# A change to a kernel

A Trainium2 kernel in raw Bass. Each change is traced through the code before it is run; then its result is given, and at the end why.

## The inputs

From the reference program:

~~~python
kernel_name = 'mk_vit_tower_d1_tok_img768_r4_e8acd8'
~~~

The reference program's inputs, by name, type and shape:

~~~text
x: float32 [64, 3, 224, 224]
L0_tok_freq_weight_h: float32 [16]
L0_tok_freq_weight_w: float32 [9]
L0_tok_proj_w: float32 [192, 432]
L0_tok_proj_b: float32 [192]
L0_tok_cls_token: float32 [1, 1, 192]
L0_tok_position_embeddings: float32 [1, 197, 192]
L0_attn_A_re: float32 [192, 64]
L0_attn_A_im: float32 [192, 64]
L0_attn_B_mat: float32 [192, 64]
L0_attn_C_mat: float32 [192, 64]
L0_attn_delta: float32 [192]
L0_ffn_router_w: float32 [192, 8]
L0_ffn_w_gate: float32 [8, 192, 192]
L0_ffn_w_up: float32 [8, 192, 192]
L0_ffn_w_down: float32 [8, 192, 192]
L0_ffn_ws_gate: float32 [192, 768]
L0_ffn_ws_up: float32 [192, 768]
L0_ffn_ws_down: float32 [768, 192]
L0_ffn_sg_w: float32 [192, 1]
L0_ffn_sg_b: float32 [1]
~~~

## The kernel

This version passes the check below. Parts that the changes do not touch are left out, as marked.

~~~python
from contextlib import ExitStack
import numpy as np
import concourse.bass as bass
from concourse import mybir
F32 = mybir.dt.float32
F16 = mybir.dt.float16
U32 = mybir.dt.uint32
ALU = mybir.AluOpType
ACT = mybir.ActivationFunctionType
B, C, IMG, P = 64, 3, 224, 16
SIDE = IMG // P
NPATCH = SIDE * SIDE
HALF = NPATCH // 2
SEQ = NPATCH + 1
D = 192
DH = D // 2
KH, KW = P, P // 2 + 1
NFREQ = KH * KW
FCH = NFREQ // 2
NST = 64
E, HE, HS = 8, 192, 768
EPS = 1e-5
SCALE = 16.0
GI = 4
NG = B // GI
# ... lines 26 to 31 left out
QG, RQ = 4, 32
KA, KB = 15, 14
KL = KA * KB
CG = 8
NCG = D // CG
TC = NPATCH
DQ = DH // 2
SKIP = KL - SEQ
RW = SKIP + 1 + HALF + TC
AREA = max(12 * GT, NPATCH * DQ)
NEARLY = AREA // (CG * TC)
NTOK = B * SEQ
# ... lines 44 to 53 left out
W_EXPERT = 4 * HE + 2 * D
# ... lines 55 to 63 left out
OWN = 8
SPARE = HELD // NT * NT
# ... lines 66 to 74 left out
def pixel_fold():
    pairs, selfs = [], []
    for r in range(P):
        for s in range(P):
# ... lines 79 to 81 left out
            elif (r, s) < q:
                pairs.append(((r, s), q))
    first = [p for p, _ in pairs] + selfs[:2]
    second = [q for _, q in pairs] + selfs[:2]
    return first, second, len(pairs), selfs[2:]
def dft_constants():
    first, _, npairs, rest = pixel_fold()
# ... lines 89 to 92 left out
    fa = np.stack([col(p) * (1.0 if n < npairs else 0.5) for n, p in enumerate(first)], 1)
    fx = np.zeros((NFREQ, C, ROWS))
    for c in range(C):
        for rep in range(3):
            for k, p in enumerate(rest):
                for j in range(QG):
                    fx[:, c, RQ * j + rep * 6 + c * 2 + k] = col(p)
    fa = fa.reshape(2, FCH, ROWS).transpose(1, 0, 2)
    fx = fx.reshape(2, FCH, C, ROWS).transpose(1, 0, 2, 3)
# ... lines 102 to 112 left out
def pixel_slots(area, spare):
    held = AREA // GT
    at = [area[:, n * GT:(n + 1) * GT] for n in range(held)]
    at += [spare[:, n * GT:(n + 1) * GT] for n in range(2 * NSLOT - held)]
    return at[0::2], at[1::2]
def load_pixels(sp, io, x_in, xa, xb, g, c):
    n = C * g + c
    for dst, src in ((xa, "xa"), (xb, "xb")):
        sp.dma_start(dst[n % NSLOT], io[src][g, :, c]).then_inc(x_in[n % NSLOT], 16)
def pieces_of(region, shapes):
    views, at = [], 0
    for shape in shapes:
        size = int(np.prod(shape))
        flat = region[:, at:at + size]
        if len(shape) == 2:
            flat = flat.rearrange("p (a d) -> p a d", a=shape[0])
        elif len(shape) == 3:
            flat = flat.rearrange("p (k a d) -> p k a d", k=shape[0], a=shape[1])
        views.append(flat)
        at += size
    assert at <= region.shape[1]
# ... lines 134 to 147 stand in the diff
        def sem(name):
            return ctx.enter_context(nc.semaphore(name))
        free = [u[:, k, b:b + B // 4].rearrange("p b d -> p (b d)") for k in range(2) for b in (B // 2, 3 * B // 4)]
        ssm, v, p, q, t1, t2, t4, t8, t14, ta, tb, pos = pieces_of(
            free[0], ((5, DH), (2, DH), (2, DH), (4, DH)) + ((2, DH),) * 7 + ((2, D),))
        zqd, = pieces_of(free[1], ((2, DH, KB),))
        zq = zqd.rearrange("p k d b -> p k b d")[:, :, ::-1]
        sr, si, cl = pieces_of(free[2], ((2, KA // 2, DH),) * 2 + ((2, D),))
# ... lines 156 to 162 left out
        w_of = sb("w_of", [ROWS, QG, D], F16)
        signs = sb("signs", [ROWS, 2 + QG])
        kf = sb("kf", [CG * KA, NCG, CG * KB])
        zero = sb("zero", [DH, RW - KL])
        hc = sb("hc", [3, D])
        cst = sb("cst", [3, 6])
        cmv = sb("cmv", [3, 2])
        cve = sb("cve", [3, 1])
        crs = sb("crs", [3, 1])
        uc = sb("uc", [3, D])
# ... lines 173 to 178 stand in the diff
        add_h, add_l = (x[0:HALF, GT:GT + D].bitcast(F16) for x in weights["stage"])
        add = sb("add", [HALF, 2, D])
        at = 2 * NSLOT * GT - AREA
        size = GI * 2 * D
        h = [spare[0:HALF, at + i * size:at + (i + 1) * size].rearrange("p (m k d) -> p m k d", m=GI, k=2)
             for i in range(NH)]
        st = sb("st", [HALF, GI * 2, 6])
        mv = [sb(f"e_mv{i}", [HALF, GI * 2, 2]) for i in range(NH)]
        mhalf = sb("mhalf", [HALF, GI * 2, 1])
        ve = [sb(f"e_ve{i}", [HALF, GI * 2, 1]) for i in range(NH)]
        nm = [sb(f"e_nm{i}", [HALF, GI * 2, 1]) for i in range(NH)]
        rs = [sb(f"e_rs{i}", [HALF, GI * 2, 1]) for i in range(NH)]
        nb = [sb(f"e_nb{i}", [HALF, GI * 2, 1]) for i in range(NH)]
        ident = consts["ident"]
# ... lines 193 to 203 stand in the diff
        KG, NK = 8, NCG // GI
        block = ctx.enter_context(nc.Block())
        @block.sync
        def _(sp):
            def load_rest(m):
                sp.dma_start(xe[m % 2][:], io["xe"][m]).then_inc(e_in[m % 2], 16)
            def taps_rows(first, last, done):
                sp.wait_ge(s["kf_ready"], -(-last // GI))
                for i in range(CG):
# ... lines 213 to 229 stand in the diff
                    load_rest(g // QG)
                if g == KG + NK:
                    taps_rows(0, ready, "taps_out")
                for c in range(C):
                    n = C * g + c
                    if n >= NSLOT:
                        if c == 0:
# ... lines 237 to 254 stand in the diff
            act.dma_start(cl[0:3], io["cls"][:]).then_inc(s["loaded_c"], 16)
            act.dma_start(signs[:], io["signs"][:]).then_inc(s["loaded_c"], 16)
            act.dma_start(consts["ident"][:], io["ident"][:]).then_inc(s["loaded_c"], 16)
            act.dma_start(add[:], io["pos"][0]).then_inc(s["loaded_c"], 16)
            act.dma_start(pos[0:HALF], io["pos"][1]).then_inc(s["loaded_c"], 16)
            def taps_first():
                with nc.allow_non_contiguous_dma(reason="one tap of each channel"):
                    for n in range(2):
                        for q in range(2):
                            rows = taps[n * DH:(n + 1) * DH, KL - 1].rearrange("(g q c) -> q g c", q=2, c=CG // 2)
                            dst = k0[:, n * DH + q * DQ:n * DH + (q + 1) * DQ]
                            act.dma_start(dst.rearrange("p (g c) -> p g c", c=CG // 2),
                                         rows[q:q + 1]).then_inc(s["k0_in"], 16)
            def rest_high(m):
                act.wait_ge(e_in[m % 2], 16 * (m // 2 + 1))
                if m >= 1:
                    act.wait_ge(s["es_ready"], m)
                nc.scalar.copy(eh[:], xe[m % 2]).then_inc(s["eh_ready"], 1)
            def evict(g):
# ... lines 274 to 276 left out
                if g >= NH:
                    act.wait_ge(s[f"h_out{i}"], 32 * (g // NH))
                    act.wait_ge(s["u_ready"], g - NH + 1)
                    act.wait_ge(s["stats_ready"], g - NH + 1)
                for m in range(GI - by_act(g), GI):
                    act.wait_ge(s["tokens_ready"], GI * g + m + 1)
                    nc.scalar.mul(h[i][:, m].rearrange("p k d -> p (k d)"), ps[0:HALF, GI * (g % 2) + m, 0:2 * D],
                                  1.0 / SCALE).then_inc(s["h_act"], 1)
            def store(g):
# ... lines 286 to 288 left out
                rows = resid.rearrange("(b l) d -> b l d", l=SEQ)[GI * g:GI * (g + 1), 1:SEQ]
                for k in range(2):
                    act.dma_start(rows[:, k * HALF:(k + 1) * HALF].rearrange("b l d -> l b d"),
                                  h[g % NH][:, :, k]).then_inc(s[f"h_out{g % NH}"], 16)
            def normal(g):
                act.wait_ge(s["nb_ready"], g + 1)
                if g == NG // 2:
                    act.wait_ge(s["powers_ready"], 1)
                if g == 3 * NG // 4:
                    act.wait_ge(s["tokens_ready"], GI * (KG + NK))
                for n in range(2 * GI if g < NG - 1 else GI):
                    last = nc.scalar.activation(u[0:HALF, n % 2, GI * g + n // 2], h[g % NH][:, n // 2, n % 2],
                                                ACT.Identity, bias=nb[g % NH][:, n], scale=rs[g % NH][:, n])
                last.then_inc(s["u_ready"], 1)
            def taps_out_of(r):
                for name, count in all_evictions(KG + r):
                    if count:
                        act.wait_ge(s[name], count)
                nc.scalar.copy(kf[:, r * GI:(r + 1) * GI], psk[(KG + r) % 2]).then_inc(s["kf_ready"], 1)
            act.wait_ge(s["loaded_c"], 80)
            act.wait_ge(s["wps_ready"], 1)
            nc.scalar.copy(w32[:].rearrange("p (i c) e -> p i (c e)", i=2), psw).then_inc(s["w_ready"], 1)
            act.wait_ge(s["w_ready"], 1)
            nc.scalar.copy(w_16[:], w32[:, C]).then_inc(s["w_ready"], 1)
            rest_high(0)
            act.wait_ge(s["add_ready"], 2)
            for j in range(QG):
                last = nc.scalar.mul(w_of[:, j], w_x[:], signs[:, 2 + j:3 + j])
            last.then_inc(s["w_ready"], 1)
            for step in range(NG + 3):
                if 0 < step < NG and step % QG == 0:
                    rest_high(step // QG)
                if 0 <= step - 3 < NG:
                    normal(step - 3)
                if 0 <= step - 1 < NG:
                    evict(step - 1)
                if 0 <= step - 2 - KG < NK:
                    taps_out_of(step - 2 - KG)
                if 0 <= step - 2 < NG:
                    store(step - 2)
                if step == NG + 1:
                    act.wait_ge(s["taps_rest"], 16 * CG)
                    taps_first()
                if step >= NG:
                    for name in (("w_r", "tri"), ("iota", "sgb"), ("ids", "ctab"))[step - NG]:
                        act.dma_start(consts[name][:], io[name][:]).then_inc(consts["in"], 16)
            act.wait_ge(s["uc_ready"], 2)
            for c in range(4):
                act.dma_start(mixed[c].rearrange("(b l) d -> l b d", l=SEQ)[0:1],
                              yc[0:1, c * DQ:(c + 1) * DQ].unsqueeze(1).to_broadcast([1, B, DQ])
                              ).then_inc(row_out, 16)
            for i in range(NH):
                act.wait_ge(s[f"h_out{i}"], 32 * len(range(i, NG, NH)))
        @block.gpsimd
        def _(pool):
            def rstd(g):
                i = g % NH
                pool.wait_ge(s["ve_ready"], g + 1)
                if g >= NH:
                    pool.wait_ge(s["u_ready"], g - NH + 1)
# ... lines 349 to 363 stand in the diff
            for c in range(C):
                for k in range(2):
                    nc.tensor.matmul(psw[:, c // 2, (c % 2) * D:(c % 2 + 1) * D], fa[0:FCH, k, :], pws[0:FCH, k, c, :],
                                     start=(k == 0), stop=(k == 1))
            for c in range(C):
                for k in range(2):
                    last = nc.tensor.matmul(psw[:, 1, D:2 * D], fx[0:FCH, k, c, :], pws[0:FCH, k, c, :],
                                            start=(c == 0 and k == 0), stop=(c == C - 1 and k == 1))
            last.then_inc(s["wps_ready"], 1)
            def tap_products(g, m):
                half, n = divmod((g - KG) * GI + m, NCG // 2)
                part = slice(half * NST, (half + 1) * NST)
                ch = slice(n * CG, (n + 1) * CG)
                for k in range(2):
                    last = nc.tensor.matmul(psk[g % 2][:, m], zpd[part, k, ch].rearrange("n d a -> n (d a)"),
                                            zqd[part, k, ch].rearrange("n d b -> n (d b)"),
                                            start=(k == 0), stop=(k == 1))
                return last
            for g in range(NG):
                i, j, e = g % 2, g % QG, g // QG
                if g == 0:
                    pe.wait_ge(s["w_ready"], 2)
                    pe.wait_ge(s["add_ready"], 1)
                pe.wait_ge(s["folded"], C * g + C)
                for m in range(GI):
# ... lines 389 to 392 left out
                    if m == 0 and KG <= g - 2 < KG + NK:
                        pe.wait_ge(s["kf_ready"], g - 1 - KG)
                    plain = m < GI - by_act(g)
                    if not plain:
                        for part in (add_h, add_l):
                            nc.tensor.matmul(ps[0:HALF, bank, 0:2 * D], consts["ident"][0:HALF, 0:HALF], part[:],
                                             start=(part is add_h), stop=False, skip_group_check=True)
                    for k in range(2):
                        out = ps[0:HALF, bank, k * D:(k + 1) * D]
                        t = slice((2 * m + k) * HALF, (2 * m + k + 1) * HALF)
# ... lines 403 to 405 left out
                        if j == 0 and m == 0 and k == 0:
                            pe.wait_ge(s["es_ready"], e + 1)
                            if g == 0:
                                pe.wait_ge(s["w_ready"], 3)
                        last = nc.tensor.matmul(out, es[e % 2][:, t], w_of[:, j], start=False, stop=True,
                                                skip_group_check=True)
                    if KG <= g < KG + NK:
                        if m == 0 and g == KG:
# ... lines 414 to 417 left out
        def _(dve):
# ... lines 419 to 514 left out
            def low_rows(m):
                dve.wait_ge(s["eh_ready"], m + 1)
                if m >= 2:
                    dve.wait_ge(s["tokens_ready"], GI * QG * (m - 1))
                nc.vector.scalar_tensor_tensor(out=es[m % 2], in0=eh[:], scalar=signs[:, 1:2],
                                               in1=xe[m % 2][:], op0=ALU.mult, op1=ALU.add).then_inc(s["es_ready"], 1)
            def finish(g):
                i = g % NH
                if g >= NH and by_act(g) < GI:
                    dve.wait_ge(s[f"h_out{i}"], 32 * (g // NH))
                    dve.wait_ge(s["u_ready"], g - NH + 1)
                for m in range(GI - by_act(g)):
                    dve.wait_ge(s["tokens_ready"], GI * g + m + 1)
                    nc.vector.scalar_tensor_tensor(
                        out=h[i][:, m].rearrange("p k d -> p (k d)"), in0=ps[0:HALF, GI * (g % 2) + m, 0:2 * D],
# ... lines 530 to 540 left out
                if g >= NH:
                    dve.wait_ge(s["nb_ready"], g - NH + 1)
                for n in range(2 * GI):
                    last = nc.vector.bn_aggr(mv[i][:, n], st[:, n])
                last.then_inc(s["mv_ready"], 1)
                dve.wait_ge(s["mv_ready"], g + 1)
                nc.vector.tensor_scalar(nm[i][:], mv[i][:, :, 0:1], -1.0, None, ALU.mult)
                nc.vector.tensor_scalar(ve[i][:], mv[i][:, :, 1:2], EPS, None, ALU.add).then_inc(s["ve_ready"], 1)
            dve.wait_ge(s["loaded_a"], 16)
            tt(v[:, 0], are, dl, ALU.mult)
            tt(v[:, 1], aim, dl, ALU.mult)
            step(nc.vector.tensor_scalar(v, v, 1.0 / 16, None, ALU.mult))
# ... lines 553 to 559 stand in the diff
                                    fw[0:FCH].unsqueeze(2).unsqueeze(3).to_broadcast([FCH, 2, C, D]),
                                    ALU.mult).then_inc(s["pws_ready"], 1)
            dve.wait_ge(s["loaded_c"], 80)
            tt(hc[:], cl[0:3, 0], cl[0:3, 1], ALU.add)
            step(nc.vector.bn_stats(cst[:], hc[:]))
            nc.vector.bn_aggr(cmv[:], cst[:]).then_inc(s["cmv_ready"], 1)
            tt(add[:], add[:], pos[0:HALF], ALU.add)
            both_halves = add[:].rearrange("p k d -> p (k d)")
# ... lines 568 to 570 left out
            dve.sem_inc(s["add_ready"], 1)
# ... lines 572 to 574 left out
            dve.wait_ge(s["w_ready"], 2)
            nc.vector.scalar_tensor_tensor(out=w_x[:], in0=w_16[:], scalar=signs[:, 0:1], in1=w32[:, C],
                                           op0=ALU.mult, op1=ALU.add).then_inc(s["add_ready"], 1)
# ... lines 578 to 583 left out
            for at in range(NG + 2):
                if 0 < at < NG:
                    fold(at)
                    if at % QG == 0:
                        low_rows(at // QG)
# ... lines 589 to 591 left out
            g = NG - 1
            dve.wait_ge(s["nb_ready"], NG)
            for n in range(GI, 2 * GI):
                last = nc.vector.tensor_scalar(u[0:HALF, n % 2, GI * g + n // 2], h[g % NH][:, n // 2, n % 2],
                                               rs[g % NH][:, n], nb[g % NH][:, n], ALU.mult, ALU.add)
            last.then_inc(s["u_ready"], 1)
            dve.wait_ge(s["k0_in"], 64)
            dve.wait_ge(s["uc_ready"], 1)
            nc.vector.scalar_tensor_tensor(out=yc[:], in0=k0[:], scalar=1.0 / SCALE, in1=uc[0:1, :],
                                           op0=ALU.mult, op1=ALU.mult).then_inc(s["uc_ready"], 1)
def store_mixed(queue, y, mixed, n, done, first, last):
# ... lines 603 to 609 stand in the diff
        def sem(name):
            return ctx.enter_context(nc.semaphore(name))
# ... lines 612 to 618 stand in the diff
        t_in = [sem(f"t_in{i}") for i in range(NTAP)]
        conv0, conv1, y0, y1 = (sem(n) for n in ("conv0", "conv1", "y0", "y1"))
        block = ctx.enter_context(nc.Block())
        def channel(n, q, c):
            return n // HG * DH + q * DQ + n % HG * CQ + c
        @block.sync
# ... lines 625 to 633 stand in the diff
                sp.wait_ge(conv1, n - NEARLY + 1)
                load(n)
            for n in range(HG + NTAP, NCG):
                sp.wait_ge(conv1, n - NTAP + 1)
                load(n)
            for n in range(2):
                load_weights(sp, io, weights, n)
            sp.wait_ge(row_out, 16 * 4)
        @block.tensor
        def _(pe):
            for n in range(NCG):
                if n < HG:
                    tile = early[n % NEARLY]
                    pe.wait_ge(early_in[n % NEARLY], 32 * (n // NEARLY + 1))
                else:
                    tile = t[n % NTAP]
                    pe.wait_ge(t_in[n % NTAP], 32 * ((n - HG) // NTAP + 1))
                for bank, (done, used) in enumerate(((conv0, y0), (conv1, y1))):
                    if n >= 2:
                        pe.wait_ge(used, n - 1)
                    for c in range(2 * bank, 2 * bank + 2):
# ... lines 655 to 666 stand in the diff
            at = n % HG * CQ + 2 * bank
            return y[n // HG][:, :, at:at + 2].rearrange("p l c -> p c l")
        def sums(n, bank):
            return ps[:, 2 * (n % 2) + bank, 0:2 * TC].rearrange("p (c l) -> p c l", c=2)
        @block.scalar
        def _(act):
            for n in range(NCG):
                if n == HG:
                    act.wait_ge(y0, HG)
                    act.wait_ge(y1, HG)
                    store_mixed(act, y[0], mixed, 0, block_stored, 0, FIRST_IMAGES)
                act.wait_ge(conv0, n + 1)
                nc.scalar.mul(out_view(n, 0), sums(n, 0), 1.0 / SCALE).then_inc(y0, 1)
            act.wait_ge(y0, NCG)
            act.wait_ge(y1, NCG)
            store_mixed(act, y[1], mixed, 1, block_stored, 0, BLOCK_IMAGES)
            store_mixed(act, y[1], mixed, 1, y_stored, BLOCK_IMAGES, FIRST_IMAGES)
        @block.vector
        def _(dve):
            for n in range(NCG):
# ... lines 687 to 691 left out
def load_weights(queue, io, weights, n):
    at, width = weight_pieces()[n]
    queue.dma_start(weights["stage"][n % 2][:, 0:width], io["w_all"][:, at:at + width]).then_inc(weights["in"][n % 2], 16)
def load_constants(nc, io, ctx):
    def sb(name, shape, dt=F32):
        return ctx.enter_context(nc.sbuf_tensor(name, shape, dt))
    k = {"w_r": sb("wrf", [128, 2, E + 1]),
# ... lines 699 to 704 left out
         "in": ctx.enter_context(nc.semaphore("const_in"))}
    return k
def feed_forward(nc, io, spare, area, block_stored, y_stored, weights, resid, mixed, routed, parts, out, consts):
    with ExitStack() as ctx:
        t = {"w": [ctx.enter_context(nc.sbuf_tensor(f"ffn_w_{n}", [128, W_COLS], F16)) for n in ("hi", "lo")],
             "ident": consts["ident"],
             "units": ctx.enter_context(nc.sbuf_tensor("units", [128, 2, NU], U32)),
             "expert": ctx.enter_context(nc.sbuf_tensor("expert", [128, NU], F32)),
             "pairs": ctx.enter_context(nc.sbuf_tensor("pairs", [128, 1], U32)),
             "xt": [ctx.enter_context(nc.sbuf_tensor(f"xt{i}", [128, 3, BT], F16)) for i in range(XR)],
             "alpha": [ctx.enter_context(nc.sbuf_tensor(f"alpha{i}", [128, NT], F32)) for i in range(XR)],
             "sums": [ctx.enter_context(nc.sbuf_tensor("sums", [128, OWN, D], F32))[:]]
             + [x[:, 0:HELD * D].rearrange("p (t d) -> p t d", d=D) for x in (spare, area)]}
        shared_expert(nc, io, t, spare, area, block_stored, y_stored, weights, resid, mixed, routed, out, consts)
        routed_experts(nc, t, weights, routed, parts)
        finish(nc, t, weights, parts, out)
# ... lines 721 to 728 left out
def sums_of(t, b, nt):
    n = b * NT
    part = 0 if n < OWN else 1 if n < OWN + SPARE else 2
    at = n - (0, OWN, OWN + SPARE)[part]
    return t["sums"][part][:, at:at + nt]
def shared_expert(nc, io, t, spare, area, block_stored, y_stored, weights, resid, mixed, routed, out, consts):
    with ExitStack() as ctx:
        def sb(name, shape, dt=F32):
            return ctx.enter_context(nc.sbuf_tensor(name, shape, dt))
        def sem(name):
            return ctx.enter_context(nc.semaphore(name))
# ... lines 740 to 743 left out
        wrf, tri, ids, ctab = (consts[n] for n in ("w_r", "tri", "ids", "ctab"))
# ... lines 745 to 750 left out
        iota, sgb = consts["iota"], consts["sgb"]
        mhalf = sb("mhalf2", [128, NT, 1])
        eps = sb("eps2", [128, NT, 1])
        pieces = weight_pieces()
        stage = weights["stage"]
        staged = weights["in"]
# ... lines 757 to 773 left out
        fill = stage[0][:, 0:NT * RX // 2].bitcast(U32).rearrange("p (t d) -> p t d", t=NT)
# ... lines 775 to 782 left out
        both = sb("both", [128, NT, E])
# ... lines 784 to 793 left out
        over = stage[0][:, table_at:table_at + E * NBLK].rearrange("p (e b) -> p e b", e=E)
        units = sb("units_of", [128, E])
        table_at += E * NBLK
        starts = stage[0][:, table_at:table_at + (E + 1) * E].rearrange("p (a e) -> p a e", e=E)
        start = sb("start", [128, E + 1])
        jump = sb("jump", [128, E + 1])
        ge, gj = (stage[1][:, i * NU * (E + 1):(i + 1) * NU * (E + 1)].rearrange("p (u e) -> p u e", u=NU)
# ... lines 801 to 811 left out
        psx = ctx.enter_context(nc.psum_tensor("psx", [128, 2, 512], F32))
        pso = ctx.enter_context(nc.psum_tensor("pso", [128, 2, 512], F32))
        px16 = [psx[:, i].bitcast(F16) for i in range(2)]
        names = ("spare_out", "area_out", "oh_ready", "rank_ps", "ranks_read", "slots_ready", "last_block",
                 "sent0", "sent1", "sent2", "carried", "table", "fill_clear", "fill_ready", "base_ready", "fillers", "stage_hi", "stage_lo", "wrf_hi", "wr_ready", "memsets",
                 "rows_in0", "rows_in1", "h2_ready", "stats_ready", "mv_ready", "nm_ready", "ve_ready", "rs_ready", "nb_ready", "xn_ready",
# ... lines 818 to 833 left out
        def rows(dram, b, nt):
            at = b * BT if nt == NT else SHIFT
            return dram[bass.ds(at, nt * 128)].rearrange("(t p) d -> p t d", p=128)
        @block.sync
        def _(sp):
            def load(b, q, nt):
                sp.dma_start(hin[q][:, 0:nt], rows(resid, b, nt)).then_inc(s[f"rows_in{q}"], 16)
                for c in range(4):
                    sp.dma_start(yin[q][:, 0:nt, c * DQ:(c + 1) * DQ],
                                 rows(mixed[c], b, nt)).then_inc(s[f"rows_in{q}"], 16)
            def stage_in(n):
                if n >= 2:
                    sp.wait_ge(s["stage_lo"], n - 1)
                load_weights(sp, io, weights, n)
            sp.wait_ge(block_stored, 64)
# ... lines 849 to 851 left out
            sp.wait_ge(y_stored, 32)
            load(1, 1, NT)
            def store_rest(n, x, done, first, last):
                y = x[:, 0:NPATCH * DQ].rearrange("p (l d) -> p l d", l=NPATCH)
                store_mixed(sp, y, mixed, n, s[done], first, last)
            cut = (FIRST_IMAGES + B) // 2
            store_rest(0, spare, "spare_out", FIRST_IMAGES, B)
            for b in range(NBLK - 2):
# ... lines 860 to 864 left out
                if b == 1:
                    store_rest(1, area, "area_out", FIRST_IMAGES, cut)
                if b == 2:
                    store_rest(1, area, "area_out", cut, B)
# ... lines 869 to 877 left out
            for e in range(E):
                at = nc.sync.value_load(base_u[0:1, e:e + 1], min_val=e * CAP, max_val=e * CAP + NTOK)
                sp.dma_start(routed[bass.ds(at, UNIT)].rearrange("(t p) d -> p t d", p=128),
# ... lines 881 to 883 left out
        def _(pe):
# ... lines 885 to 894 left out
            def router(b, nt):
                pe.wait_ge(s["xt_0"], b + 1)
                pe.wait_ge(s["xt_a"], b + 1)
                for t in range(nt):
                    o = psx[:, 1, 256 + 16 * t:256 + 16 * t + E + 1]
                    ts = slice(t * 128, (t + 1) * 128)
# ... lines 901 to 913 left out
            def up(c):
# ... lines 915 to 917 left out
                for k, (ps, done) in enumerate(((psg, "g_ps"), (psu, "u_ps"))):
                    cols = slice(m * 128, (m + 1) * 128)
# ... lines 920 to 924 left out
            def down(c):
                b, m = divmod(c, NSH)
                pe.wait_ge(s["hl_ready"], c + 1)
                for t in range(NT):
# ... lines 929 to 931 left out
                    ts = slice(t * 128, (t + 1) * 128)
# ... lines 933 to 938 left out
            pe.wait_ge(consts["in"], 96)
# ... lines 940 to 962 left out
        def _(act):
            act.wait_ge(consts["in"], 96)
# ... lines 965 to 967 left out
            def normal(b, nt):
                act.wait_ge(s["nb_ready"], b + 1)
# ... lines 970 to 1003 left out
            def stage_high(n):
                at, width = pieces[n]
                act.wait_ge(staged[n % 2], 16 * (n // 2 + 1))
                nc.scalar.mul(w[0][:, at:at + width], stage[n % 2][:, 0:width], SCALE).then_inc(s["stage_hi"], 1)
# ... lines 1008 to 1032 left out
        def _(pool):
            nc.gpsimd.memset(mhalf[:], -0.5).then_inc(s["memsets"], 1)
# ... lines 1035 to 1038 left out
            def rstd(b, nt):
# ... lines 1040 to 1044 left out
                nc.gpsimd.tensor_tensor(rs[:, 0:nt], ve[:, 0:nt], mhalf[:, 0:nt], ALU.pow).then_inc(s["rs_ready"], 1)
                pool.wait_ge(s["rs_ready"], b + 1)
                pool.wait_ge(s["nm_ready"], b + 1)
                nc.gpsimd.tensor_tensor(nb[:, 0:nt], nm[:, 0:nt], rs[:, 0:nt], ALU.mult).then_inc(s["nb_ready"], 1)
# ... lines 1049 to 1089 left out
        def _(dve):
            dve.wait_ge(s["memsets"], 4)
            dve.wait_ge(consts["in"], 96)
            dve.wait_ge(s["wrf_hi"], 2)
            nc.vector.tensor_tensor(wr[1][:], wrf[:], wr[0][:], ALU.subtract).then_inc(s["wr_ready"], 1)
            def add(b, q, nt):
                dve.wait_ge(s[f"rows_in{q}"], 40 * (b - q) + 80)
                if b * NT >= OWN:
                    early = b * NT < OWN + SPARE
                    dve.wait_ge(s["spare_out" if early else "area_out"], 32 if early else 64)
# ... lines 1100 to 1107 left out
                if b:
                    dve.wait_ge(s["nb_ready"], b)
# ... lines 1110 to 1117 left out
            def logits(b, q, nt):
                dve.wait_ge(s["lg_ps"], b + 1)
                src = psx[:, 1, 256:256 + 16 * nt].rearrange("p (t e) -> p t e", e=16)[:, :, 0:E + 1]
# ... lines 1121 to 1215 left out
                step(nc.vector.tensor_copy(t["pairs"][:], pairf[:]))
# ... lines 1217 to 1282 left out
def routed_experts(nc, t, weights, routed, parts):
    with ExitStack() as ctx:
        def sb(name, shape, dt=F32):
            return ctx.enter_context(nc.sbuf_tensor("unit_" + name, shape, dt))
# ... lines 1287 to 1309 left out
        psx = ctx.enter_context(nc.psum_tensor("u_turn", [128, 2, 512], F32))
        pso = ctx.enter_context(nc.psum_tensor("u_out", [128, 2, 512], F32))
        px16 = [psx[:, i].bitcast(F16) for i in range(2)]
        names = ("x_in0", "x_in1", "xt_ps", "xt_d", "xt_a", "words_ready", "parts_ready", "meta", "g_ps", "u_ps", "c_ps", "sg0_ready",
                 "sg1_ready", "h0_ready", "h1_ready", "h0h_ready", "h0l_ready", "h1h_ready", "h1l_ready", "down",
                 "y_a", "y_d", "sent0", "sent1", "turn", "begun", "const_ready")
        s = {name: ctx.enter_context(nc.semaphore("r_" + name)) for name in names}
        block = ctx.enter_context(nc.Block())
        def pairs(eng):
            return eng.value_load(t["pairs"][0:1, 0:1], min_val=MIN_UNITS // 2 - 1,
# ... lines 1320 to 1326 left out
        def table(eng, row, i):
            lo, hi = ((0, XROWS - UNIT), (W_SHARED, W_SHARED + (E - 1) * W_EXPERT))[row]
            return eng.value_load(t["units"][0:1, row, bass.ds(i, 1)], min_val=lo, max_val=hi)
# ... lines 1330 to 1333 left out
        def _(sp):
            n = pairs(nc.sync)
            def load(i, q):
# ... lines 1337 to 1339 left out
                sp.dma_start(xu[q][:], routed[bass.ds(at, UNIT)].rearrange("(t p) d -> p t d", p=128)
# ... lines 1341 to 1344 left out
        def _(pe):
            n = pairs(nc.tensor)
# ... lines 1347 to 1357 left out
            def up(i, q):
# ... lines 1359 to 1364 left out
                for k, (ps, done) in enumerate(((psg, "g_ps"), (psu, "u_ps"), (psc, "c_ps"))):
                    a, b = k * 128, 2 * HE + k * 128
                    prods = ((0, a, 0), (1, a, 0), (0, a, 2), (0, b, 1), (1, b, 1))
                    for m, (part, off, c) in enumerate(prods):
                        last = nc.tensor.matmul(ps[:], w[part][:, bass.ds(col + off, 128)], xt[q][:, c],
                                                start=(m == 0), stop=(m == 4))
                    last.then_inc(s[done], 1)
            def down(i, q):
# ... lines 1373 to 1380 left out
                for k in range(NT):
                    o = pso[:, k // 2, (k % 2) * D:(k % 2 + 1) * D]
                    for m, (h, part, off) in enumerate(prods):
                        last = nc.tensor.matmul(o, h[q][:, k * 128:(k + 1) * 128],
                                                w[part][:, bass.ds(col + off, D)],
# ... lines 1386 to 1396 left out
        def _(act):
            n = pairs(nc.scalar)
            S = slice(128 - H1, 128)
# ... lines 1400 to 1428 left out
        def _(pool):
            n = pairs(nc.gpsimd)
            def send(i, q):
# ... lines 1432 to 1436 left out
                for k in range(NT):
                    nc.gpsimd.indirect_dma_start(
                        out=parts[:, :], out_offset=bass.IndirectOffsetOnAxis(ap=token[q][:, k:k + 1], axis=0),
                        in_=y[q][:, k, :], in_offset=None, bounds_check=2 * NTOK - 1,
                        oob_is_err=False).then_inc(s[f"sent{q}"], 16)
            nc.gpsimd.memset(const[:], 0.0).then_inc(s["const_ready"], 1)
            nc.gpsimd.memset(span[:], float(NTOK)).then_inc(s["const_ready"], 1)
            pool.wait_ge(s["const_ready"], 2)
# ... lines 1445 to 1452 left out
        def _(dve):
            n = pairs(nc.vector)
            S = slice(128 - H1, 128)
            def keep_words(i, q):
                dve.wait_ge(s[f"x_in{q}"], 8 * (i - q) + 16)
                nc.vector.tensor_copy(words[:, bass.ds(i * NT, NT)], xu[q][:, :, XW // 2:RX // 2]
                                      ).then_inc(s["words_ready"], 1)
            def meta(i, q):
                dve.wait_ge(s["words_ready"], i + 1)
                word = words[:, bass.ds(i * NT, NT)]
                first = word[:, :, 1:2].bitcast(F32)
                expert = t["expert"][:, bass.ds(i, 1)]
                nc.vector.scalar_tensor_tensor(out=shift[:].unsqueeze(2), in0=first, scalar=expert,
                                               in1=span[:].unsqueeze(2), op0=ALU.is_equal,
                                               op1=ALU.mult).then_inc(s["parts_ready"], 1)
                nc.vector.scalar_tensor_tensor(out=gate1[:].unsqueeze(2), in0=first, scalar=expert,
# ... lines 1469 to 1489 left out
            dve.wait_ge(s["const_ready"], 2)
# ... lines 1491 to 1512 left out
def finish(nc, t, weights, parts, out):
    with ExitStack() as ctx:
        def sb(name, shape, dt=F32):
            return ctx.enter_context(nc.sbuf_tensor("end_" + name, shape, dt))
        def sem(name):
            return ctx.enter_context(nc.semaphore("e_" + name))
# ... lines 1519 to 1521 left out
        y = [sb(f"part{i}", [128, 2, NT, D]) for i in range(RING)]
        sg = [weights["stage"][0][:, i * BT:(i + 1) * BT] for i in range(2)]
        hf = [weights["stage"][1][:, i * BT:(i + 1) * BT] for i in range(2)]
# ... lines 1525 to 1541 left out
        def _(sp):
# ... lines 1543 to 1554 left out
            for b in range(NBLK):
# ... lines 1556 to 1558 left out
                for k in range(2):
                    at = k * NTOK + start(b)
                    sp.dma_start(y[b % RING][:, k, 0:nt], parts[at:at + nt * 128].rearrange("(t p) d -> p t d", p=128)
# ... lines 1562 to 1566 left out
        def _(pe):
            def up(c):
# ... lines 1569 to 1571 left out
                for k, (ps, done) in enumerate(((psg, g_ps), (psu, u_ps))):
                    cols = slice(m * 128, (m + 1) * 128)
# ... lines 1574 to 1620 left out
        def _(dve):
# ... lines 1622 to 1655 left out
                if c % NSH == 1 and c > NSH:
                    token_out(NOW + c // NSH - 1)
                elif c >= 2:
                    combine(done)
                    done += 1
            low(CHUNKS - 1)
            token_out(NBLK - 1)
            for b in range(done, NBLK):
# ... lines 1664 to 1669 stand in the diff
    parts = nc.dram_tensor("parts", (2 * NTOK, D), F32, kind="Internal").ap()
    with ExitStack() as outer:
        y_stored = outer.enter_context(nc.semaphore("y_stored"))
        area = outer.enter_context(nc.sbuf_tensor("area", [128, AREA], F32))
        spare = outer.enter_context(nc.sbuf_tensor("spare", [128, NPATCH * DQ], F32))
        consts = load_constants(nc, io, outer)
        weights = {"stage": [outer.enter_context(nc.sbuf_tensor(f"stage{i}", [128, W_EXPERT], F32)) for i in range(2)],
                   "in": [outer.enter_context(nc.semaphore(f"stage_in{i}")) for i in range(2)]}
        block_stored = outer.enter_context(nc.semaphore("block_stored"))
        row_out = outer.enter_context(nc.semaphore("row_out"))
        early_in = [outer.enter_context(nc.semaphore(f"early_in{i}")) for i in range(NEARLY)]
# ... lines 1681 to 1688 stand in the diff
    signs = np.zeros((ROWS, 2 + QG), np.float32)
    for j in range(QG):
        signs[RQ * j + 6:RQ * j + 12, 0] = -1.0
        signs[RQ * j + 12:RQ * j + 18, 1] = -1.0
        signs[RQ * j:RQ * j + NX, 2 + j] = 1.0
    iota = np.broadcast_to(np.arange(E, dtype=np.float32), (128, NT, E))
    slot = np.arange(NT)[None] * 128 + np.arange(128)[:, None]
# ... lines 1696 to 1702 left out
    fields, at = {}, 0
# ... lines 1704 to 1718 left out
    for name, (at, width) in fields.items():
        t[:, at:at + width] = values[name]
    return t
def layout(inputs):
    g = {k.replace("L0_", ""): np.asarray(v) for k, v in inputs.items()}
    first, second, _, rest = pixel_fold()
    x = g["x"].reshape(B, C, SIDE, P, SIDE, P).transpose(1, 3, 5, 0, 2, 4).reshape(C, P * P, NG, GT)
    def pick(pix):
        return x[:, [r * P + s for r, s in pix]]
    a = {"xa": pick(first).transpose(2, 1, 0, 3), "xb": pick(second).transpose(2, 1, 0, 3)}
    rest = pick(rest).transpose(2, 0, 1, 3).reshape(NG, 2 * C, GT)
    a["xe"] = np.zeros((NG // QG, QG, RQ, GT), np.float32)
    a["xe"][:, :, 0:NX] = np.tile(rest, (1, 3, 1)).reshape(NG // QG, QG, NX, GT)
    a["xe"] = a["xe"].reshape(NG // QG, ROWS, GT)
    a["pw"] = g["tok_proj_w"].T.reshape(C, 2, FCH, D).transpose(2, 1, 0, 3)
    wh = np.repeat(g["tok_freq_weight_h"], KW).reshape(2, FCH)
    ww = np.tile(g["tok_freq_weight_w"], KH).reshape(2, FCH)
    a["freq"] = np.stack([wh, ww]).transpose(2, 0, 1)
    pos = g["tok_position_embeddings"][0]
    bias = np.broadcast_to(g["tok_proj_b"], (HALF, 2, D))
    a["pos"] = np.stack([bias, pos[1:].reshape(2, HALF, D).transpose(1, 0, 2)])
    a["cls"] = np.broadcast_to(np.stack([g["tok_cls_token"][0, 0], pos[0]]), (3, 2, D))
    def states(m):
        m = m.reshape(2, 2, NCG // 2, CG // 2, NST).transpose(0, 4, 2, 1, 3)
# ... lines 1743 to 1762 left out
def kernel(**inputs):
# ... lines 1764 to 1767 left out
    arrays, io = {}, {}
    for name, a in layout(inputs).items():
        arrays[f"in_{name}_dram"] = a
        io[name] = nc.dram_tensor(f"in_{name}_dram", a.shape, _mybir.dt.from_np(a.dtype), kind="ExternalInput").ap()
    out = nc.dram_tensor("out_0_dram", (OUT_ROWS, D), _mybir.dt.float32, kind="ExternalOutput").ap()
    build(nc, io, out)
    r = _run(nc, [arrays], core_ids=[0])
    return r.results[0]["out_0_dram"][:NTOK].reshape(B, SEQ, D)
~~~

## The check

Each version is built for the chip and then run in the instruction-level simulator with its race detector on. The run must end, and the outputs must be finite and agree with the reference within bounds. A version can fail by a data race, a semaphore race, a deadlock, NaN or inf, wrong values, a read of memory that it has not written, or a refusal by the build. The simulator fills memory that was never written with NaN and refuses most reads of bytes that still belong to an earlier tile.

## Change 1, to the kernel above

~~~diff
--- before.py
+++ after.py
@@ -134,14 +134,15 @@
     return views
 def toeplitz_slots(area):
     size = CG * TC
-    return [area[0:HALF + 1, i * size:(i + 1) * size].rearrange("p (q c t) -> p q c t", q=2, c=CG // 2)
+    return [area[0:HALF + 1, i * size:(i + 1) * size].rearrange("p (q c t w) -> p q c t w", q=2, c=CG // 4, w=2)
             for i in [*range(NEARLY // 2, NEARLY), *range(NEARLY // 2)]]
-def load_toeplitz(queue, taps, tile, n, landed):
-    queue.dma_start(tile[0:HALF].rearrange("p q c t -> p (q c) t"),
-                    bass.AP(taps.tensor, n * (CG * RW) + SKIP + 1, [(1, HALF), (RW, CG), (1, TC)])).then_inc(landed, 16)
-    queue.dma_start(tile[HALF:HALF + 1].rearrange("p q c t -> p (q c) t"),
-                    bass.AP(taps.tensor, n * (CG * RW) + SKIP, [(RW * D, 1), (RW, CG), (1, TC)])).then_inc(landed, 16)
-def embed(nc, io, u, area, taps, resid, mixed, consts, early_in, row_out, yc, spare, weights):
+def load_toeplitz(queue, pairs, tile, n, landed):
+    at, step = n * CG * RW, (2 * RW, CG // 2)
+    queue.dma_start(tile[0:HALF].rearrange("p q c t w -> p (q c) (t w)"),
+                    bass.AP(pairs.tensor, at + 2 * (SKIP + 1), [(2, HALF), step, (1, 2 * TC)])).then_inc(landed, 16)
+    queue.dma_start(tile[HALF:HALF + 1].rearrange("p q c t w -> p (q c) (t w)"),
+                    bass.AP(pairs.tensor, at + 2 * SKIP, [(RW * D, 1), step, (1, 2 * TC)])).then_inc(landed, 16)
+def embed(nc, io, u, area, taps, pairs, resid, mixed, consts, early_in, row_out, yc, spare, weights):
     with ExitStack() as ctx:
         def sb(name, shape, dt=F32):
             return ctx.enter_context(nc.sbuf_tensor(name, shape, dt))
@@ -173,6 +174,10 @@
         k0 = sb("k0", [1, D])
         xa, xb = pixel_slots(area, spare)
         xe = [x[:, 0:GT] for x in weights["stage"]]
+        ready = -(-NEARLY // GI) * GI
+        parts = ((0, ready, slice(0, ready * CG // 2)), (ready, NCG, slice(128 - (NCG - ready) * CG // 2, 128)))
+        raw = weights["stage"][0][:, 0:2 * RW].rearrange("p (w t) -> p w t", w=2)
+        paired = weights["stage"][1][:, 0:2 * RW].rearrange("p (t w) -> p t w", w=2)
         eh = sb("eh", [ROWS, GT], F16)
         esb = sb("esb", [ROWS, 2, GT], F16)
         es = [esb[:, i] for i in range(2)]
@@ -193,11 +198,11 @@
         ps = ctx.enter_context(nc.psum_tensor("ps", [128, 2 * GI, 512], F32))
         psw = ps[:, GI:GI + 2, 0:2 * D]
         psk = [ps[0:CG * KA, i * GI:(i + 1) * GI, 2 * D:2 * D + CG * KB] for i in range(2)]
-        names = ("loaded_w", "loaded_a", "loaded_c", "pws_ready", "wps_ready", "w_ready", "add_ready",
+        names = ("sp_in", "loaded_a", "loaded_c", "pws_ready", "wps_ready", "w_ready", "add_ready",
                  "cmv_ready", "cve_ready", "uc_ready", "vector_done", "powers_ready",
                  "kf_ready", "taps_out", "taps_rest", "k0_in", "out_done",
                  "folded", "eh_ready", "es_ready", "tokens_ready", "h_act", "h_dve", "stats_ready", "mv_ready", "ve_ready", "rs_ready", "nb_ready",
-                 "const_ready", "u_ready", "h_out0", "h_out1", "h_out2")
+                 "pool_ready", "u_ready", "h_out0", "h_out1", "h_out2")
         s = {name: sem(name) for name in names}
         x_in = [sem(f"x_in{i}") for i in range(NSLOT)]
         e_in = [sem(f"e_in{i}") for i in range(2)]
@@ -213,17 +218,23 @@
                     dst = bass.AP(taps.tensor, (first * CG + i) * RW, [(KB, KA), (CG * RW, last - first), (1, KB)])
                     sp.dma_start(dst, kf[i * KA:(i + 1) * KA, first:last, i * KB:(i + 1) * KB]).then_inc(s[done], 16)
             for dst, src in ((freq, "freq"), (pw, "pw"), (fa, "fa"), (fx, "fx")):
-                sp.dma_start(dst[0:FCH], io[src][:]).then_inc(s["loaded_w"], 16)
+                sp.dma_start(dst[0:FCH], io[src][:]).then_inc(s["sp_in"], 16)
             for n in range(C):
                 load_pixels(sp, io, x_in, xa, xb, 0, n)
             load_rest(0)
             for n in range(C, NSLOT):
                 load_pixels(sp, io, x_in, xa, xb, n // C, n % C)
             load_rest(1)
-            sp.wait_ge(s["const_ready"], 1)
+            sp.wait_ge(s["pool_ready"], 1)
             for n in range(2):
                 sp.dma_start(taps[n * DH:(n + 1) * DH, KL:RW], zero[:]).then_inc(s["taps_out"], 16)
-            ready = -(-NEARLY // GI) * GI
+            def raw_taps(part):
+                first, last, at = parts[part]
+                sp.dma_start(raw[at], taps[first * CG:last * CG].rearrange("(p w) t -> p w t", w=2)).then_inc(s["sp_in"], 16)
+            def pairs_rows(part):
+                first, last, at = parts[part]
+                sp.wait_ge(s["pool_ready"], 3 + part)
+                sp.dma_start(pairs[first * CG // 2:last * CG // 2], paired[at]).then_inc(s["taps_out"], 16)
             for g in range(NG):
                 if g % QG == 0 and g >= 2 * QG:
                     sp.wait_ge(s["es_ready"], g // QG - 1)
@@ -237,18 +248,27 @@
                             sp.wait_ge(s["tokens_ready"], GI * (g - NSLOT // C + 1))
                         sp.wait_ge(s["folded"], n - NSLOT + 1)
                         load_pixels(sp, io, x_in, xa, xb, g, c)
+                if g == KG + NK:
+                    sp.wait_ge(s["taps_out"], 16 * (2 + CG))
+                    sp.wait_ge(s["es_ready"], NG // QG - 1)
+                    raw_taps(0)
             taps_rows(ready, NCG, "taps_rest")
             sp.wait_ge(s["tokens_ready"], GI * (KG + NK))
             sp.wait_ge(s["uc_ready"], 1)
             sp.dma_start(u[HALF:HALF + 1, 0], uc[0:1].unsqueeze(1).to_broadcast([1, B, D])).then_inc(s["out_done"], 16)
             sp.dma_start(resid.rearrange("(b l) d -> l b d", l=SEQ)[0:1],
                          hc[0:1, :].unsqueeze(1).to_broadcast([1, B, D])).then_inc(s["out_done"], 16)
-            sp.wait_ge(s["taps_out"], 16 * (2 + CG))
+            pairs_rows(0)
+            sp.wait_ge(s["taps_rest"], 16 * CG)
+            raw_taps(1)
+            sp.wait_ge(s["taps_out"], 16 * (3 + CG))
             for n, tile in enumerate(toeplitz_slots(area)):
                 if n == NEARLY // 2:
+                    pairs_rows(1)
                     sp.wait_ge(s["tokens_ready"], GI * NG)
-                load_toeplitz(sp, taps, tile, n, early_in[n])
+                load_toeplitz(sp, pairs, tile, n, early_in[n])
             sp.wait_ge(s["out_done"], 16 * 2)
+            sp.wait_ge(s["taps_out"], 16 * (4 + CG))
         @block.scalar
         def _(act):
             act.dma_start(ssm, io["ssm"][:]).then_inc(s["loaded_a"], 16)
@@ -349,15 +369,24 @@
                 nc.gpsimd.tensor_tensor(rs[i][:], ve[i][:], mhalf[:], ALU.pow).then_inc(s["rs_ready"], 1)
                 pool.wait_ge(s["rs_ready"], g + 1)
                 nc.gpsimd.tensor_tensor(nb[i][:], nm[i][:], rs[i][:], ALU.mult).then_inc(s["nb_ready"], 1)
-            nc.gpsimd.memset(zero[:], 0.0).then_inc(s["const_ready"], 1)
-            nc.gpsimd.memset(mhalf[:], -0.5).then_inc(s["const_ready"], 1)
-            pool.wait_ge(s["const_ready"], 2)
+            nc.gpsimd.memset(zero[:], 0.0).then_inc(s["pool_ready"], 1)
+            nc.gpsimd.memset(mhalf[:], -0.5).then_inc(s["pool_ready"], 1)
+            pool.wait_ge(s["pool_ready"], 2)
             pool.wait_ge(s["cmv_ready"], 1)
             nc.gpsimd.tensor_scalar(cve[:], cmv[:, 1:2], EPS, None, ALU.add).then_inc(s["cve_ready"], 1)
             pool.wait_ge(s["cve_ready"], 1)
             nc.gpsimd.tensor_tensor(crs[:], cve[:], mhalf[0:3, 0], ALU.pow).then_inc(s["cve_ready"], 1)
+            def pair(part):
+                at = parts[part][2]
+                pool.wait_ge(s["sp_in"], 16 * (5 + part))
+                pool.wait_ge(s["es_ready"], NG // QG)
+                nc.gpsimd.tensor_copy(paired[at].rearrange("p t w -> p w t"), raw[at]).then_inc(s["pool_ready"], 1)
             for g in range(NG):
                 rstd(g)
+                if g in (KG + NK - 2, NG - 2):
+                    pool.wait_ge(s["nb_ready"], g + 1)
+                    pair(int(g == NG - 2))
+                    pool.wait_ge(s["pool_ready"], 3 + int(g == NG - 2))
         @block.tensor
         def _(pe):
             pe.wait_ge(s["pws_ready"], 1)
@@ -553,7 +582,7 @@
             order = 8
             step(nc.vector.tensor_scalar(p, v, 1.0 / order, None, ALU.mult))
             step(nc.vector.tensor_scalar(p[:, 0], p[:, 0], 1.0, None, ALU.add))
-            dve.wait_ge(s["loaded_w"], 64)
+            dve.wait_ge(s["sp_in"], 64)
             step(nc.vector.scalar_tensor_tensor(out=fw[0:FCH], in0=freq[0:FCH, 0], scalar=SCALE, in1=freq[0:FCH, 1],
                                                 op0=ALU.mult, op1=ALU.mult))
             nc.vector.tensor_tensor(pws[0:FCH], pw[0:FCH],
@@ -603,7 +632,7 @@
     for q in range(2):
         rows = mixed[2 * n + q].rearrange("(b l) d -> b (l d)", l=SEQ)[first:last, DQ:SEQ * DQ]
         queue.dma_start(rows, y[q * B + first:q * B + last].rearrange("p l d -> p (l d)")).then_inc(done, 16)
-def mix(nc, u, area, y_stored, taps, mixed, early_in, row_out, spare, block_stored, io, weights):
+def mix(nc, u, area, y_stored, pairs, mixed, early_in, row_out, spare, block_stored, io, weights):
     with ExitStack() as ctx:
         def sb(name, shape, dt=F32):
             return ctx.enter_context(nc.sbuf_tensor(name, shape, dt))
@@ -612,7 +641,7 @@
         CQ = CG // 2
         HG = NCG // 2
         NTAP = 4
-        t = [sb(f"toeplitz{i}", [HALF + 1, 2, CQ, TC]) for i in range(NTAP)]
+        t = [sb(f"toeplitz{i}", [HALF + 1, 2, CQ // 2, TC, 2]) for i in range(NTAP)]
         early = toeplitz_slots(area)
         y = [x[:, 0:NPATCH * DQ].rearrange("p (l d) -> p l d", l=NPATCH) for x in (spare, area)]
         ps = ctx.enter_context(nc.psum_tensor("conv", [128, 4, 512], F32))
@@ -625,9 +654,9 @@
         def _(sp):
             def load(n):
                 if n < HG:
-                    load_toeplitz(sp, taps, early[n % NEARLY], n, early_in[n % NEARLY])
+                    load_toeplitz(sp, pairs, early[n % NEARLY], n, early_in[n % NEARLY])
                 else:
-                    load_toeplitz(sp, taps, t[n % NTAP], n, t_in[n % NTAP])
+                    load_toeplitz(sp, pairs, t[n % NTAP], n, t_in[n % NTAP])
             for n in range(HG, HG + NTAP):
                 load(n)
             for n in range(NEARLY, HG):
@@ -655,12 +684,12 @@
                         col = (c % 2) * TC
                         for q in range(2):
                             o = ps[q * B:(q + 1) * B, 2 * (n % 2) + bank, col:col + TC]
-                            nc.tensor.matmul(o, u[0:HALF + 1, 0, :, channel(n, q, c)], tile[:, q, c, ::-1],
+                            nc.tensor.matmul(o, u[0:HALF + 1, 0, :, channel(n, q, c)], tile[:, q, c // 2, ::-1, c % 2],
                                              start=True, stop=False)
                         for q in range(2):
                             o = ps[q * B:(q + 1) * B, 2 * (n % 2) + bank, col + HALF:col + TC]
                             last = nc.tensor.matmul(o, u[0:HALF, 1, :, channel(n, q, c)],
-                                                    tile[0:HALF, q, c, ::-1][:, 0:HALF],
+                                                    tile[0:HALF, q, c // 2, ::-1, c % 2][:, 0:HALF],
                                                     start=False, stop=True)
                     last.then_inc(done, 1)
         def out_view(n, bank):
@@ -1664,6 +1693,7 @@
                 combine(b)
 def build(nc, io, out):
     taps = nc.dram_tensor("taps", (D, RW), F32, kind="Internal").ap()
+    pairs = nc.dram_tensor("tap_pairs", (D // 2, RW, 2), F32, kind="Internal").ap()
     resid = nc.dram_tensor("resid", (NTOK, D), F32, kind="Internal").ap()
     mixed = nc.dram_tensor("mixed", (4, NTOK, DQ), F32, kind="Internal").ap()
     routed = nc.dram_tensor("routed", (XROWS, RX // 2), U32, kind="Internal").ap()
@@ -1681,8 +1711,8 @@
         with ExitStack() as ctx:
             u = ctx.enter_context(nc.sbuf_tensor("u", [128, 2, B, D], F32))
             yc = ctx.enter_context(nc.sbuf_tensor("yc", [1, D], F32))
-            embed(nc, io, u, area, taps, resid, mixed, consts, early_in, row_out, yc, spare, weights)
-            mix(nc, u, area, y_stored, taps, mixed, early_in, row_out, spare, block_stored, io, weights)
+            embed(nc, io, u, area, taps, pairs, resid, mixed, consts, early_in, row_out, yc, spare, weights)
+            mix(nc, u, area, y_stored, pairs, mixed, early_in, row_out, spare, block_stored, io, weights)
         feed_forward(nc, io, spare, area, block_stored, y_stored, weights, resid, mixed, routed, parts, out, consts)
 def constants():
     fa, fx = dft_constants()
~~~

### Trace

1. The hunks in the diff's order.
 - `toeplitz_slots`, `load_toeplitz`: area tiles become `(q c t w)`; the source is the DRAM tensor `pairs`.
 - `embed` set-up: `ready`, `parts`, `raw` on `stage[0]`, `paired` on `stage[1]`.
 - Names: `loaded_w` becomes `sp_in`, `const_ready` becomes `pool_ready`.
 - SP: `raw_taps`, `pairs_rows`, new waits on `taps_out`, `es_ready`, `taps_rest`.
 - Pool: `pair(0)` after `rstd(12)`, `pair(1)` after `rstd(14)`.
 - DVE: the wait for 64 moves to `sp_in`.
 - `mix`: parameter, `t` shape, loads, matmul moving operand.
 - `build`: `tap_pairs` `(D // 2, RW, 2)` and the calls.

2. Numbers. HALF = 98, KL = 210, SKIP = 13, RW = 13+1+98+196 = 308, NCG = 24, NG = 16, KG = 8, NK = 6. GT's line is left out; 4 images of 196 give 784, so AREA = 9408 and NEARLY = 9408 // 1568 = 6. Hence `ready` = 8, and `parts` = (0, 8, partitions 0:32), (8, 24, partitions 64:128). Part 0 holds 64 channels in 32 pairs; part 1 holds 128 channels in 64 pairs. Both slices match their row counts.

3. Tile indexing. 1568 = 2·2·196·2, so the area view is `[99, 2, 2, 196, 2]`, and `t` has the same shape with `CQ // 2` = 2. `(q c)` merges, since 784 = 2·392, and `(t w)` is 392 contiguous elements. The destination is `[98, 4, 392]`, the source `[(2, 98), (616, 4), (1, 392)]`: equal shapes.
 Pair row 4n starts at 4n·616 = 2464n, and `n * CG * RW` is 2464n. Partition p, time t, word w reads position 14+p+t of channel 8n+2j+w. The last position is 14+97+195 = 306, below 308. Row 98 starts at position 13, as before.

4. Does the matmul select the same channel? Previously slot (q, c) held channel 4q+c. Now `tile[:, q, c // 2, ::-1, c % 2]` takes pair 2q+c//2, word c%2: channel 4q+c again. The moving operand becomes 98 or 99 partitions by 196 elements at step -2, and `[:, 0:HALF]` still takes the last 98 times reversed. An element step along the free dimension is legal; the Trainium skill puts the partition restriction on dim 0 only, and dim 0 is unchanged. Values agree.

5. Do `raw` and `paired` collide with other residents of the stages? Both cover columns 0:616. `xe` covers 0:784 of each stage; `add_h` and `add_l` begin at column 784. Only `xe` overlaps.
 `xe[0]` receives m = 0 and 2. `raw_taps(0)` follows `sp.wait_ge(s["es_ready"], NG // QG - 1)`, that is 3, so `low_rows(2)` has finished. That instruction waited `eh_ready` 3, so ACT's copy from `xe[0]` has finished too. No later load targets `xe[0]`.
 `xe[1]` receives m = 1 and 3; `pair` waits `es_ready` 4, which by the same chain covers `low_rows(3)` and its ACT copy. Closed.

6. Is `taps` complete before each raw read? By g = 14 `taps_out` has two zero-fill DMAs and eight from `taps_rows(0, ready)`: 160 = 16·(2+CG), every increment then issued. Columns 210:308 come from zero and 0:210 from the rows. For part 1, `taps_rest` 128 is all eight remaining DMAs. The waits demand full counts, as the Trainium skill's DMA page requires for landed data.

7. Can `sp_in` be met by the wrong increments? DVE waits 64, the first four loads. The fifth is issued only after `es_ready` 3, which DVE produces after that wait. Pool waits 80; the sixth is issued after `pairs_rows(0)` waits `pool_ready` 3, which `pair(0)` raises after its wait for 80. Then 96 is all six. No mixture is possible.
 `pool_ready` is 1, 2, 3, 4, all from Pool. SP's wait for 1 needs the `zero` memset, the first issued on a strict FIFO engine. The fourth needs `raw_taps(1)`, which follows SP's wait for 3.
 `taps_out` reaches 176 with `pairs_rows(0)` and is waited before `pairs_rows(1)` is issued; the final wait is 192. Closed.

8. Pool copies. `paired[at].rearrange("p t w -> p w t")` and `raw[at]` are both `[32, 2, 308]`, later `[64, 2, 308]`, F32 in SBUF, so there is no PSUM operand. Neighbouring Pool instructions touch rs, nb and nm; the copy is fenced by `nb_ready` before and `pool_ready` after. `pairs_rows` waits 3 and 4. `raw_taps(1)` writes partitions 64:128, `pair(0)` reads 0:32, and `pairs_rows(0)` reads 0:32 while `pair(1)` writes 64:128: disjoint.

9. Is there a cycle at `pair(0)`? Pool stops after `rstd(12)` until `raw_taps(0)` lands. SP reaches that at the end of g = 14, needing `kf_ready` 2 (ACT step 11), `tokens_ready` 48 with NSLOT // C = 3 (groups 0 to 11), and `folded` 36. NSLOT's line is left out; nine slots fit spare exactly with three `h` buffers: 4704 + 4608 = 9312 of 9408. ACT step 11 runs `normal(8)`, needing `nb_ready` 9. None of these needs `rstd(13)`. `low_rows(3)` occurs at DVE trip 12 and needs `load_rest(3)`, issued by SP at g = 12, before the new waits. No cycle.

10. Is there a cycle at `pair(1)`? It needs `raw_taps(1)`, hence `taps_rest`, hence `kf_ready` 6 at ACT step 15. That step first runs `normal(12)`, needing `nb_ready` 13 and `tokens_ready` 56. SP itself first needs `tokens_ready` 56, `uc_ready` 1 and `pool_ready` 3. The g = 15 loads need `tokens_ready` 52 and `folded` 39. All precede `rstd(15)`. DVE's last wait for `nb_ready` 16 is not upstream of SP. Closed.

11. Who writes `pairs` before the Toeplitz reads? Early tiles 0 to 5 use pair rows 0 to 23, inside part 0's 32 rows, after `taps_out` 176. Mix starts at n = 12, row 48, in part 1; `sp.wait_ge(s["taps_out"], 16 * (4 + CG))` ends embed after all 96 rows landed. Tiles 6 and 7 use rows 24 to 31, written too. The reuse of `area` keeps its `tokens_ready` waits of 56 and 64.

12. `load_weights` in mix overwrites the stages; the last read of `paired` is covered by 192 and the last read of `raw` by `pool_ready` 4. `taps_first` keeps `taps_rest` 128, and SP now completes `taps_out` 160 before issuing those DMAs, so its order is stronger. SBUF does not grow. Whether an unprinted line still uses `loaded_w` or `const_ready` cannot be checked; every printed use in `embed` is renamed.

13. Weighing. No fault was found. The riskiest new access is Pool's write of `paired` over `xe[1]`, closed by `pool.wait_ge(s["es_ready"], NG // QG)`; the riskiest new stall is `pair(0)`, closed by SP needing only groups up to 11. The forecast is a pass.

Verdict before the run: it passes the check (chance of passing: 88 in 100).

### Result

The version passed the check. It also gave the right result on a Trainium2 chip.

## Why change 1 passed

A near version failed with a data race:

~~~text
RaceCondition: Serialization hazard (Pool instruction with Q7 core 4 reading SBUF partitions 64-79 then Pool instruction with Q7 core 0 reading SBUF partitions 64-79): the earlier instruction is Pool instruction #40 and engine Pool is only synchronized with Pool instructions through #39 when the current instruction issues; two Q7 cores both reading, or both writing, the same 16 SBUF partitions at the same time can corrupt data and hang the Pool engine (seen on trn2 hardware). Make the Pool engine wait for the earlier instruction's completion before it issues the current one.
Earlier instruction:
[cut]
~~~

From that version to this one (the hunks that bear on the fault; 7 others are left out):

~~~diff
--- before.py
+++ after.py
@@ -379,13 +379,13 @@
             def pair(part):
                 at = parts[part][2]
-                pool.wait_ge(s["raw_in"], 16 * (part + 1))
+                pool.wait_ge(s["sp_in"], 16 * (5 + part))
                 pool.wait_ge(s["es_ready"], NG // QG)
-                nc.gpsimd.tensor_copy(paired[at].rearrange("p t w -> p w t"), raw[at]).then_inc(s["pairs_ready"], 1)
+                nc.gpsimd.tensor_copy(paired[at].rearrange("p t w -> p w t"), raw[at]).then_inc(s["pool_ready"], 1)
             for g in range(NG):
                 rstd(g)
-                if g == KG + NK - 2:
-                    pair(0)
-                if g == NG - 2:
-                    pair(1)
+                if g in (KG + NK - 2, NG - 2):
+                    pool.wait_ge(s["nb_ready"], g + 1)
+                    pair(int(g == NG - 2))
+                    pool.wait_ge(s["pool_ready"], 3 + int(g == NG - 2))
         @block.tensor
         def _(pe):
~~~

The change most easily breaks at Pool's second copy. `pair(1)` works on partitions 64:128, so by the start-partition rule Q7 core 0 handles 64-79. The rstd instructions run on HALF = 98 partitions from 0, so core 4 handles 64-79 there.

Pool's program order does not hold one core back for another. The Trainium skill's GPSIMD page says so for a read of what another core wrote. That two cores merely reading the same 16 partitions is also a hazard comes from the message.

`pool.wait_ge(s["nb_ready"], g + 1)`, 15 at g = 14, makes the multiply of `rstd(14)` complete before the copy issues. `pool.wait_ge(s["pool_ready"], 3 + int(g == NG - 2))`, 4 there, makes the copy complete before `rstd(15)`, whose operands start at 0 again.

The near version went from `rstd(14)` into `pair(1)` with waits only on `raw_in` and `es_ready`. Neither covers the multiply that raises `nb_ready`. The message's core 4 then core 0 on 64-79 fits that multiply (likely instruction #40) followed by the copy. It also lacked the wait after the copy; the cut message does not show that side. `pair(0)` starts at partition 0, so its core map matches its neighbours'.

The trace in hindsight. The forecast was right. Step 8 decided it: "fenced by `nb_ready` before and `pool_ready` after" names both protecting waits. It never says that `pair(1)` shifts the core map, and its list "rs, nb and nm" omits `ve` and `mhalf`, which the next rstd reads. Step 13 then ranks other risks first.

Step 9 is false in "fit spare exactly": its own 9312 of 9408 leaves 96 columns. Its nine slots are a guess from left-out lines. GT's line is left out too, but the printed `reshape(C, P * P, NG, GT)` in `layout` forces 784. NH = 3 rests on a left-out line, though the printed names `h_out0` to `h_out2` agree with it. The other counts recompute: 160, 176, 192, 2464 and 306.

The pass settles the doubt about leftover `loaded_w` or `const_ready` in step 12, and the stalls of steps 9 and 10 for the runs made.

To carry over. When a Pool compute instruction starting at a nonzero partition is placed among Pool instructions starting at 0, map each one's Q7 cores from its own start.
